# Mixture-of-experts tile pipeline: number of tiles run by the gather, transpose, two layers and scatter on all engines

A Trainium2 kernel in raw Bass, reviewed for correctness before it was run.

## The reference

~~~python
import numpy as np
import jax
import jax.numpy as jnp
def _softmax(x, axis=-1):
    return jax.nn.softmax(x, axis=axis)
def _gelu(x):
    return jax.nn.gelu(x, approximate=True)
def _silu(x):
    return jax.nn.silu(x)
def _sigmoid(x):
    return jax.nn.sigmoid(x)
def _layernorm(x, axis=-1, eps=1e-05):
    m = jnp.mean(x, axis=axis, keepdims=True)
    v = jnp.var(x, axis=axis, keepdims=True)
    return (x - m) / jnp.sqrt(v + eps)
def _scatter_add(tgt, idx, src, axis=0):
    return tgt.at[idx].add(src)
def _segment_sum(src, seg, n):
    return jax.ops.segment_sum(src, seg, n)
kernel_name = 'mk_xattn_ffn_d1_seqx_r8_5f9640'
def setup_inputs(seed: int=0):
    np.random.seed(seed)
    _w = jnp.asarray
    def _rec_inputs():
        import jax
        import jax.numpy as jnp
        _rk = jax.random.key(seed)
        x = -0.000125 + 0.9999 * jax.random.normal(jax.random.fold_in(_rk, 1), (64, 128, 128), jnp.float32)
        _lenS = 128 - jax.random.randint(jax.random.fold_in(_rk, 7), (64,), 0, max(1, 128 // 4) + 1, jnp.int32)
        _lenS2 = 77 - jax.random.randint(jax.random.fold_in(_rk, 8), (64,), 0, max(1, 77 // 4) + 1, jnp.int32)
        _ctx_768P = jax.random.normal(jax.random.fold_in(_rk, 11), (64, 16, 96), jnp.float32)
        _ctx_768c = jax.random.dirichlet(jax.random.fold_in(_rk, 511), 0.3 * jnp.ones((16,), jnp.float32), (64, 77))
        _ctx_768t = jnp.einsum('bsk,bkd->bsd', _ctx_768c, _ctx_768P)
        _ctx_768t = _ctx_768t * jax.lax.rsqrt(jnp.mean(jnp.square(_ctx_768t)) + 1e-12) * 0.953939
        ctx_768 = -7.36909e-05 + 0.999899 * (_ctx_768t + 0.3 * jax.random.normal(jax.random.fold_in(_rk, 611), (64, 77, 96), jnp.float32))
        return (x, ctx_768)
    x, ctx_768 = _rec_inputs()
    def _L0_xattn_setup():
        import jax, jax.numpy as jnp
        import numpy as np
        import math
        E = 128
        EV = 128
        FFN = 512
        DINO = 96
        B, S, P = (64, 64, 32)
        def bitnet_linear(x, W, b):
            w_scale = jnp.maximum(jnp.mean(jnp.abs(W)), 1e-05)
            qW = jnp.sign(W) * (jnp.abs(W) > 0.5 * w_scale).astype(W.dtype)
            i_scale = jnp.maximum(jnp.max(jnp.abs(x)), 1e-08) / 127.0
            qx = jnp.clip(jnp.round(x / i_scale), -128.0, 127.0)
            out = jnp.einsum('...i,oi->...o', qx, qW) * (w_scale * i_scale)
            return out + b
        key = jax.random.key(seed)
        ks = iter(jax.random.split(key, 32))
        def lin_w(fin, fout):
            return jax.random.normal(next(ks), (fout, fin), jnp.float32) * math.sqrt(2.0 / fin)
        return {'text_embeddings': jax.random.normal(next(ks), (B, S, E), jnp.float32), 'dinov2_features': jax.random.normal(next(ks), (B, P, DINO), jnp.float32), 'W_d2v': lin_w(DINO, EV), 'b_d2v': jnp.zeros((EV,), jnp.float32), 'W_img': lin_w(EV, E), 'b_img': jnp.zeros((E,), jnp.float32), 'W_txt': lin_w(E, E), 'b_txt': jnp.zeros((E,), jnp.float32), 'W_att0': lin_w(E, E // 2), 'b_att0': jnp.zeros((E // 2,), jnp.float32), 'W_att1': lin_w(E, E // 2), 'b_att1': jnp.zeros((E // 2,), jnp.float32), 'W_f1': lin_w(2 * E, FFN), 'b_f1': jnp.zeros((FFN,), jnp.float32), 'W_f2': lin_w(FFN, E), 'b_f2': jnp.zeros((E,), jnp.float32)}
    _L0_xattn_all = _L0_xattn_setup()
    _L0_xattn_in = {k: v for k, v in _L0_xattn_all.items() if k in ('W_d2v', 'b_d2v', 'W_img', 'b_img', 'W_txt', 'b_txt', 'W_att0', 'b_att0', 'W_att1', 'b_att1', 'W_f1', 'b_f1', 'W_f2', 'b_f2')}
    del _L0_xattn_all
    def _L0_ffn_setup():
        import math
        import jax, jax.numpy as jnp
        import numpy as np
        D_MODEL = 128
        D_FF = 512
        N_EXPERTS = 8
        CAPACITY_FACTOR = 1.25
        L, B = (64, 8)
        def _route(tokens, router_w):
            T = tokens.shape[0]
            E = router_w.shape[0]
            capacity = int(math.ceil(T / E * CAPACITY_FACTOR))
            logits = tokens @ router_w.T
            probs = jax.nn.softmax(logits, axis=-1)
            top1_idx = jnp.argmax(probs, axis=-1)
            top1_prob = jnp.max(probs, axis=-1)
            order = jnp.lexsort((-top1_prob, top1_idx))
            sorted_e = top1_idx[order]
            counts = jnp.bincount(top1_idx, length=E)
            start = jnp.cumsum(counts) - counts
            pos_in_group = jnp.arange(T) - start[sorted_e]
            keep_sorted = pos_in_group < capacity
            keep = jnp.zeros((T,), bool).at[order].set(keep_sorted)
            return jnp.where(keep, top1_idx, 0).astype(jnp.int32)
        key = jax.random.key(seed)
        ks = jax.random.split(key, 6)
        s_in = 1.0 / math.sqrt(D_MODEL)
        s_ff = 1.0 / math.sqrt(D_FF)
        return {'x': jax.random.normal(ks[0], (L, B, D_MODEL), dtype=jnp.float32), 'router_w': jax.random.uniform(ks[1], (N_EXPERTS, D_MODEL), minval=-s_in, maxval=s_in), 'W1': jax.random.uniform(ks[2], (N_EXPERTS, D_MODEL, D_FF), minval=-s_in, maxval=s_in), 'b1': jax.random.uniform(ks[3], (N_EXPERTS, D_FF), minval=-s_in, maxval=s_in), 'W2': jax.random.uniform(ks[4], (N_EXPERTS, D_FF, D_MODEL), minval=-s_ff, maxval=s_ff), 'b2': jax.random.uniform(ks[5], (N_EXPERTS, D_MODEL), minval=-s_ff, maxval=s_ff)}
    _L0_ffn_all = _L0_ffn_setup()
    _L0_ffn_in = {k: v for k, v in _L0_ffn_all.items() if k in ('router_w', 'W1', 'b1', 'W2', 'b2')}
    del _L0_ffn_all
    return {'x': x, 'ctx_768': ctx_768, 'L0_xattn_W_d2v': _L0_xattn_in['W_d2v'], 'L0_xattn_b_d2v': _L0_xattn_in['b_d2v'], 'L0_xattn_W_img': _L0_xattn_in['W_img'], 'L0_xattn_b_img': _L0_xattn_in['b_img'], 'L0_xattn_W_txt': _L0_xattn_in['W_txt'], 'L0_xattn_b_txt': _L0_xattn_in['b_txt'], 'L0_xattn_W_att0': _L0_xattn_in['W_att0'], 'L0_xattn_b_att0': _L0_xattn_in['b_att0'], 'L0_xattn_W_att1': _L0_xattn_in['W_att1'], 'L0_xattn_b_att1': _L0_xattn_in['b_att1'], 'L0_xattn_W_f1': _L0_xattn_in['W_f1'], 'L0_xattn_b_f1': _L0_xattn_in['b_f1'], 'L0_xattn_W_f2': _L0_xattn_in['W_f2'], 'L0_xattn_b_f2': _L0_xattn_in['b_f2'], 'L0_ffn_router_w': _L0_ffn_in['router_w'], 'L0_ffn_W1': _L0_ffn_in['W1'], 'L0_ffn_b1': _L0_ffn_in['b1'], 'L0_ffn_W2': _L0_ffn_in['W2'], 'L0_ffn_b2': _L0_ffn_in['b2']}
def reference(x, ctx_768, L0_xattn_W_d2v, L0_xattn_b_d2v, L0_xattn_W_img, L0_xattn_b_img, L0_xattn_W_txt, L0_xattn_b_txt, L0_xattn_W_att0, L0_xattn_b_att0, L0_xattn_W_att1, L0_xattn_b_att1, L0_xattn_W_f1, L0_xattn_b_f1, L0_xattn_W_f2, L0_xattn_b_f2, L0_ffn_router_w, L0_ffn_W1, L0_ffn_b1, L0_ffn_W2, L0_ffn_b2):
    import jax
    import jax.numpy as jnp
    def _L0_xattn_ref(text_embeddings, dinov2_features, W_d2v, b_d2v, W_img, b_img, W_txt, b_txt, W_att0, b_att0, W_att1, b_att1, W_f1, b_f1, W_f2, b_f2):
        import jax, jax.numpy as jnp
        import numpy as np
        import math
        E = 128
        EV = 128
        FFN = 512
        DINO = 96
        B, S, P = (64, 64, 32)
        def bitnet_linear(x, W, b):
            w_scale = jnp.maximum(jnp.mean(jnp.abs(W)), 1e-05)
            qW = jnp.sign(W) * (jnp.abs(W) > 0.5 * w_scale).astype(W.dtype)
            i_scale = jnp.maximum(jnp.max(jnp.abs(x)), 1e-08) / 127.0
            qx = jnp.clip(jnp.round(x / i_scale), -128.0, 127.0)
            out = jnp.einsum('...i,oi->...o', qx, qW) * (w_scale * i_scale)
            return out + b
        b, s, e = text_embeddings.shape
        vis = bitnet_linear(dinov2_features, W_d2v, b_d2v)
        image_embeds = bitnet_linear(vis, W_img, b_img)
        fused = bitnet_linear(text_embeddings, W_txt, b_txt)
        inv_sqrt_e = 1.0 / math.sqrt(e)
        for Wa, ba in ((W_att0, b_att0), (W_att1, b_att1)):
            kv = bitnet_linear(image_embeds, Wa, ba)
            k = jnp.concatenate([kv, kv], axis=-1)
            scores = jnp.einsum('bse,bpe->bsp', fused, k) * inv_sqrt_e
            attn = jax.nn.softmax(scores, axis=-1)
            fused = fused + 0.1 * jnp.einsum('bsp,bpe->bse', attn, k)
        avg_img = jnp.mean(image_embeds, axis=1, keepdims=True)
        concatenated = jnp.concatenate([fused, jnp.broadcast_to(avg_img, (b, s, e))], axis=-1)
        h = jax.nn.relu(bitnet_linear(concatenated, W_f1, b_f1))
        return bitnet_linear(h, W_f2, b_f2)
    def _L0_ffn_ref(x, router_w, W1, b1, W2, b2):
        import math
        import jax, jax.numpy as jnp
        import numpy as np
        D_MODEL = 128
        D_FF = 512
        N_EXPERTS = 8
        CAPACITY_FACTOR = 1.25
        L, B = (64, 8)
        def _route(tokens, router_w):
            T = tokens.shape[0]
            E = router_w.shape[0]
            capacity = int(math.ceil(T / E * CAPACITY_FACTOR))
            logits = tokens @ router_w.T
            probs = jax.nn.softmax(logits, axis=-1)
            top1_idx = jnp.argmax(probs, axis=-1)
            top1_prob = jnp.max(probs, axis=-1)
            order = jnp.lexsort((-top1_prob, top1_idx))
            sorted_e = top1_idx[order]
            counts = jnp.bincount(top1_idx, length=E)
            start = jnp.cumsum(counts) - counts
            pos_in_group = jnp.arange(T) - start[sorted_e]
            keep_sorted = pos_in_group < capacity
            keep = jnp.zeros((T,), bool).at[order].set(keep_sorted)
            return jnp.where(keep, top1_idx, 0).astype(jnp.int32)
        Lx, Bx, D = x.shape
        T = Lx * Bx
        E = router_w.shape[0]
        tokens = x.reshape(T, D)
        final_e = _route(tokens, router_w)
        out = jnp.zeros_like(tokens)
        for e in range(E):
            h = jax.nn.relu(tokens @ W1[e] + b1[e])
            y = h @ W2[e] + b2[e]
            out = out + jnp.where((final_e == e)[:, None], y, 0.0)
        return out.reshape(Lx, Bx, D)
    x = x + _L0_xattn_ref(_layernorm(x, axis=-1), ctx_768, L0_xattn_W_d2v, L0_xattn_b_d2v, L0_xattn_W_img, L0_xattn_b_img, L0_xattn_W_txt, L0_xattn_b_txt, L0_xattn_W_att0, L0_xattn_b_att0, L0_xattn_W_att1, L0_xattn_b_att1, L0_xattn_W_f1, L0_xattn_b_f1, L0_xattn_W_f2, L0_xattn_b_f2)
    x = x + _L0_ffn_ref(_layernorm(x, axis=-1), L0_ffn_router_w, L0_ffn_W1, L0_ffn_b1, L0_ffn_W2, L0_ffn_b2)
    return x
_drawn_inputs = setup_inputs
def setup_inputs(seed=0):
    import zlib
    import numpy as np
    out = dict(_drawn_inputs(seed))
    spreads = {'L0_xattn_b_d2v': (0.0, 0.1),
     'L0_xattn_b_img': (0.0, 0.1),
     'L0_xattn_b_txt': (0.0, 0.1),
     'L0_xattn_b_att0': (0.0, 0.1),
     'L0_xattn_b_att1': (0.0, 0.269),
     'L0_xattn_b_f1': (0.0, 0.1),
     'L0_xattn_b_f2': (0.0, 0.1)}
    factors = {'L0_ffn_b1': 3.039}
    for name, (base, spread) in spreads.items():
        noise = np.random.default_rng([zlib.crc32(name.encode()), seed]).standard_normal(out[name].shape)
        drawn = base * np.exp(spread * noise) if base else spread * noise
        out[name] = jnp.asarray(drawn.astype(out[name].dtype))
    for name, factor in factors.items():
        out[name] = (out[name] * factor).astype(out[name].dtype)
    return out
~~~

## The kernel before

This version passed the check below.

Parts that the change does not touch are left out, as marked.

~~~python
from contextlib import ExitStack
import numpy as np
import concourse.bass as bass
from concourse import mybir
F32 = mybir.dt.float32
BF16 = mybir.dt.bfloat16
I32 = mybir.dt.int32
I16 = mybir.dt.int16
ALU = mybir.AluOpType
ACT = mybir.ActivationFunctionType
AX = mybir.AxisListType.X
P = 128
B = 64
S = 128
E = 128
CT = 77
DC = 96
KV = 64
FF = 512
NC = FF // P
NX = 8
T = B * S
GB = 4
G = B // GB
GT = GB * S
GC = GB * CT
CP = 112
CJ = B * CT // CP
CAP = int(np.ceil(T / NX * 1.25))
NT = T // P + NX
RING = 12
DEPTH = 4
COPY = 6
LAG = 10
NQ = CJ // 4
QC = 4 * CP
NP = 4
PC = B * CT // NP
XP = 8
OWN = (0, 3, 6)
VG = 10
GR = 4
XW = E + 2
MAGIC = 12582912.0
EPS = 1e-5
LEVELS = 7
HALF = 4 ** LEVELS
HT = 16
FAR = 32768
WIDTHS = (DC, E, E, E, E, NC * 2 * E, FF)
COUNTS = (E * DC, E * E, E * E, KV * E, KV * E, FF * 2 * E, E * FF)
D2V, IMG, TXT, ATT0, ATT1, F1, F2 = range(7)
NSMALL = 7 + NC + 3
Q_CTX, Q_VIS, Q_IMG, Q_X, Q_CAT, Q_H = range(6)
def wait(eng, sem, value):
    if not isinstance(value, int) or value > 0:
        eng.wait_ge(sem, value)
def wait_alone(eng, sem, value, passed):
    if not isinstance(value, int) or value > 0:
        eng.wait_ge(sem, value)
        eng.sem_inc(passed, 1)
def for_loop(eng, start, end, body):
    with eng.Fori(start, end) as i:
        body(i)
class Chain:
    def __init__(self, eng, sem):
        self.eng, self.sem, self.base, self.count = eng, sem, 0, 0
    def link(self, ins):
        ins.then_inc(self.sem, 1)
        self.count += 1
    def join(self):
        self.eng.wait_ge(self.sem, self.base + self.count)
    def loop(self, start, end, per, body):
        first = self.base + self.count
        with self.eng.Fori(start, end) as i:
            self.base, self.count = (i - start) * per + first, 0
            body(i)
            assert self.count == per, self.count
        self.base, self.count = first + (end - start) * per, 0
def xattn_moe(nc, x, ctx_in, weights, biases, router_w, W1, b1, W2, b2, out):
    rows = nc.dram_tensor("token_rows", (T, XW), F32).ap()
    with ExitStack() as stack:
        def sb(name, shape, dtype=F32):
            return stack.enter_context(nc.sbuf_tensor(name, shape, dtype))
        def sem(name):
            return stack.enter_context(nc.semaphore(name))
        psum = stack.enter_context(nc.psum_tensor("psum", [P, 8, 512], F32))
        ident = sb("ident", [P, P])
        ident_b = sb("ident_b", [P, P], BF16)
        ones = sb("ones", [P, P])
        ones_b = sb("ones_b", [P, P], BF16)
        not_before_b = sb("not_before_b", [P, P], BF16)
        same_expert = sb("same_expert", [P, P])
        magic = sb("magic", [P, 1])
# ... lines 95 to 300 left out
        s_y = sem("result_ready")
        s_o = [sem(f"scattered{n}") for n in range(RING)]
        s_prep = sem("tile_prepared")
        s_gt = sem("gathered_transposed")
# ... lines 305 to 313 left out
        WOFF = [sum(WIDTHS[:k]) for k in range(7)]
# ... lines 315 to 338 left out
        def _(sp):
# ... lines 340 to 359 left out
            rows_t = rows.rearrange("(t p) w -> p t w", p=P)
            with sp.Fori(0, G) as i:
                sp.wait_ge(s_xn2, i + 1)
                sp.dma_start(rows_t[:, bass.ds(i * GB, GB), :], xall[:, bass.ds(i * GB, GB), :]).then_inc(s_rows, 16)
# ... lines 364 to 370 left out
        def _(pool):
# ... lines 372 to 432 left out
            def norm(l, i, n):
                pool.wait_ge(s_r[l], i + 1)
                pr = prob[l][n % 2]
                pool.tensor_tensor(pr, pr, arec[:, l, :].unsqueeze(2).to_broadcast([P, GB, CT]), ALU.mult
                                   ).then_inc(s_p[l], 1)
            def residual(i):
                xr = xall[:, bass.ds(i * GB, GB), 0:E]
                pool.tensor_tensor(xr, xr, bf2[:, :].unsqueeze(1).to_broadcast([P, GB, E]), ALU.add).then_inc(s_res, 1)
            def step(t, n, last):
                if last < G:
                    norm(0, t, n)
                if 2 <= last < G + 2:
                    norm(1, t - 2, n + 2)
                if last < G:
                    residual(t)
            pool.wait_ge(s_small, 16 * NSMALL)
            pool.wait_ge(s_amax, Q_X + 1)
            attention_steps(lambda a, b, body: for_loop(pool, a, b, body), step)
            def normalise(i):
                xr = xall[:, bass.ds(i * GB, GB), :]
                wait_alone(pool, s_rs, i + 1, s_passed)
                wait_alone(pool, s_x2t, i, s_passed)
                pool.tensor_tensor(xs[:, :, :], xr[:, :, 0:E], xr[:, :, E:E + 1].to_broadcast([P, GB, E]), ALU.subtract
                                   ).then_inc(s_xm2, 1)
                wait_alone(pool, s_xm2, i + 1, s_passed)
                pool.tensor_tensor(xs[:, :, :], xs[:, :, :], xr[:, :, E + 1:E + 2].to_broadcast([P, GB, E]), ALU.mult
                                   ).then_inc(s_xn2, 1)
            def step(t, n, last):
                if 3 <= last < G + 3:
                    normalise(t - 3)
            hidden_steps(lambda a, b, body: for_loop(pool, a, b, body), step)
            for i in range(B // HT):
                pool.wait_ge(s_ht, i + 1)
                t = slice(i * HT, (i + 1) * HT)
                pool.tensor_tensor(hot_tile[:, t, 1, :], hot[:, t, :],
                                   turn_no[:, t].unsqueeze(2).to_broadcast([P, HT, NT]), ALU.mult).then_inc(s_hu, 1)
            out_rows = out.rearrange("b s e -> (b s) e")
            pool.wait_ge(s_idx, 3)
            pool.wait_ge(s_rows, 16 * G)
            def take_indices(r, n, mine, all_, moved, copied):
                for k in range(COPY):
                    wait_alone(pool, moved[n + k], r * 16, s_passed)
                pool.tensor_copy(mine[:, n:n + COPY], all_[:, bass.ds(r * RING + n, COPY)]).then_inc(copied, 1)
                wait_alone(pool, copied, r * (RING // COPY) + (n // COPY + 1), s_passed)
            def gather(r, n):
                if n % COPY == 0:
                    take_indices(r, n, idx_in, src_of, s_g, s_ixi)
                wait_alone(pool, s_prep, (r - 1) * RING + (n + 1), s_passed)
                pool.indirect_dma_start(xg[n], None, rows, bass.IndirectOffsetOnAxis(ap=idx_in[:, n:n + 1], axis=0)
                                        ).then_inc(s_g[n], 16)
            def scatter(r, n):
                if n % COPY == 0:
                    take_indices(r, n, idx_out, dst_of, s_o, s_ixo)
                wait_alone(pool, s_y, r * RING + (n + 1), s_passed)
                pool.indirect_dma_start(out_rows, bass.IndirectOffsetOnAxis(ap=idx_out[:, n:n + 1], axis=0), y[n], None,
                                        bounds_check=T - 1, oob_is_err=False).then_inc(s_o[n], 16)
            def both(r, n):
                gather(r, n)
                scatter(r + (n - LAG) // RING, (n - LAG) % RING)
            for a in range(LAG):
                gather(a // RING, a % RING)
            for a in range(LAG, 2 * RING):
                both(a // RING, a % RING)
            with pool.Fori(2, NT // RING) as r:
                for n in range(RING):
                    both(r, n)
            for a in range(NT - LAG, NT):
                scatter(a // RING, a % RING)
            for n in range(RING):
                pool.wait_ge(s_o[n], 16 * (NT // RING))
        @block.scalar
        def _(act):
            def linear(src_bank, dst, k, b):
                return act.activation(dst, src_bank, ACT.Identity, bias=bcol[:, b:b + 1], scale=scale[:, k:k + 1])
            for k in range(5):
                act.dma_start(wslice(wraw, k), weights[k]).then_inc(s_w, 16)
            act.dma_start(wslice(wraw, F1).rearrange("p (c i) -> p c i", c=NC),
                          weights[F1].rearrange("(c p) i -> p c i", p=P)).then_inc(s_w, 16)
            act.dma_start(wslice(wraw, F2), weights[F2]).then_inc(s_w, 16)
            def scale_up(dst, src, k, done):
                act.activation(dst, src, ACT.Identity, bias=magic[0:dst.shape[0], :],
                               scale=inv[0:dst.shape[0], k:k + 1]).then_inc(done, 1)
            act.wait_ge(s_const, 14)
            act.wait_ge(s_inv, Q_CTX + 1)
            w = CJ * DC // NP
            for n in range(NP):
                v = ctx_raw[0:CP, w * n:w * n + w]
                scale_up(v, v, Q_CTX, s_fs)
            act.wait_ge(s_wtr, 1)
            act.copy(wT[0:DC, 0:P], bank_b(0)[0:DC, 0:P]).then_inc(s_wT, 1)
            act.copy(wT[:, P:3 * P], bank_b(0)[:, P:3 * P]).then_inc(s_wT, 1)
            act.copy(attT[:, :, :, :], bank_b(0)[:, 3 * P:4 * P].rearrange("p (l k) -> p l k", l=2)
                     .unsqueeze(2).to_broadcast([P, 2, 2, KV])).then_inc(s_wT, 1)
            act.wait_ge(s_wtr, 2)
            act.copy(f1T[:, :, :], bank_b(1).rearrange("p (h f) -> p h f", h=2)).then_inc(s_wT, 1)
            act.wait_ge(s_wtr, 3)
            act.copy(f2T[:, :, :], bank_b(2)[:, 0:FF].rearrange("p (c d) -> p c d", c=NC)).then_inc(s_wT, 1)
            act.wait_ge(s_wtr, 4)
            act.copy(small_wT[:, :], bank(7, NX + NX * NC)).then_inc(s_wT, 1)
            qa_v = qa[0:DC, :].rearrange("d (p j) -> d j p", j=CJ)
            for k in range(NQ):
                act.wait_ge(s_tr, k + 1)
                act.copy(qa_v[:, 4 * k:4 * k + 4, :], bank_b(3 + k % 2)[0:DC, 0:QC].rearrange("d (j p) -> d j p", j=4)
                         ).then_inc(s_trc, 1)
            def linears(first, k):
                for n in range(NQ):
                    act.wait_ge(s_mm, first + n + 1)
                    linear(bank(5 + (first + n) % 2, QC), feat[:, QC * n:QC * n + QC], k, k).then_inc(s_mmc, 1)
            act.wait_ge(s_small, 16 * NSMALL)
            act.wait_ge(s_sc, 1)
            linears(0, D2V)
            act.wait_ge(s_var, 1)
            act.activation(tmp[:, 3, :], tmp[:, 2, :], ACT.Sqrt).then_inc(s_std, 1)
            act.wait_ge(s_inv, Q_VIS + 1)
            for n in range(NP):
                scale_up(scaled[:, PC * n:PC * n + PC], feat[:, PC * n:PC * n + PC], Q_VIS, s_fs)
            act.wait_ge(s_sc, 2)
            linears(NQ, IMG)
            act.wait_ge(s_inv, Q_IMG + 1)
            for n in range(NP):
                scale_up(scaled[:, PC * n:PC * n + PC], feat[:, PC * n:PC * n + PC], Q_IMG, s_fs)
            def scale_tokens(k, done):
                act.wait_ge(s_inv, k + 1)
                w = T // XP
                for n in range(XP):
                    if n not in OWN:
                        scale_up(big[:, w * n:w * n + w], big[:, w * n:w * n + w], k, done)
            act.activation(warm[:, :], magic[0:1, :], ACT.Exp, scale=0.0)
            scale_tokens(Q_X, s_xs)
            w = T // XP
            for n in range(XP // 2):
                act.wait_ge(s_tr, NQ + n + 1)
                act.copy(xqT[:, w * n:w * n + w], bank_b(n)).then_inc(s_trc, 1)
# ... lines 566 to 602 left out
                if last < G:
                    key_tokens(t, n)
            act.wait_ge(s_sc, 4)
            operands(0, 0)
            attention_steps(lambda a, b, body: for_loop(act, a, b, body), step)
            scale_tokens(Q_CAT, s_cs)
            with act.Fori(0, G // 2) as r:
                for n in range(2):
                    for pair in range(2):
                        act.wait_ge(s_h, (r * 2 + n) * 2 + (pair + 1))
                        act.copy(hint[pair][:, bass.ds(r * 2 + n, 1), :, :].rearrange("p g c n -> p (g c) n"),
                                 psum[:, 4 * n + 2 * pair:4 * n + 2 * pair + 2, :]).then_inc(s_hcp, 1)
            act.wait_ge(s_sc, 6)
            def relu(i, n, c):
                products = hint[c // 2][:, bass.ds(i, 1), c % 2, :].rearrange("p g n -> p (g n)")
                act.activation(u[n][:, c, :], products, ACT.Relu, bias=h_bias[:, c:c + 1], scale=h_scale[:, :]
                               ).then_inc(s_relu, 1)
            def sqrt2(i):
                act.wait_ge(s_var2, i + 1)
                act.activation(tmp[:, 3, 0:GB], tmp[:, 2, 0:GB], ACT.Sqrt).then_inc(s_std2, 1)
            def x2T_out(i):
                act.wait_ge(s_x2t, i + 1)
                wait(act, s_lg, i)
                act.copy(xsT, bank(5)).then_inc(s_x2c, 1)
            def step(t, n, last):
                if 3 <= last < G + 3:
                    sqrt2(t - 3)
                if last < G - 1:
                    wait(act, s_hq, t)
                    for c in range(NC // 2):
                        relu(t + 1, 1 - n, c)
                if 4 <= last:
                    x2T_out(t - 4)
                if last < G - 1:
                    for c in range(NC // 2, NC):
                        relu(t + 1, 1 - n, c)
            hidden_steps(lambda a, b, body: for_loop(act, a, b, body), step)
            act.wait_ge(s_d, 1)
            act.activation(route(0), route(0), ACT.Exp).then_inc(s_ex, 1)
            for i in range(B // HT):
                act.wait_ge(s_ht, i + 1)
                act.activation(hot_tile[:, i * HT:(i + 1) * HT, 0, :], hot[:, i * HT:(i + 1) * HT, :], ACT.Copy,
                               scale=part_no[:, :]).then_inc(s_hp, 1)
            def gathered_out(a, n):
                act.wait_ge(s_gt, a + 1)
                wait(act, s_l1, a - (DEPTH - 1))
                act.copy(gT[n % DEPTH], bank(n % 2, P)).then_inc(s_gc, 1)
            def hidden_out(a, n):
                act.wait_ge(s_l1, a + 1)
                wait(act, s_l2, a - (DEPTH - 1))
                for c in range(NC - 1):
                    m = act.activation(hT[n % DEPTH][:, P * c:P * c + P], bank(2 + n % 2)[:, P * c:P * c + P],
                                       ACT.Relu, bias=b1_now[n % DEPTH][:, c:c + 1])
                m.then_inc(s_hc, 1)
            gathered_out(0, 0)
            gathered_out(1, 1)
            for a in range(RING):
                gathered_out(a + 2, a + 2)
                hidden_out(a, a)
            with act.Fori(1, NT // RING - 1) as r:
                for n in range(RING):
                    gathered_out(r * RING + (n + 2), n + 2)
                    hidden_out(r * RING + n, n)
            for a in range(NT - RING, NT):
                if a + 2 < NT:
                    gathered_out(a + 2, a + 2)
                hidden_out(a, a)
        @block.tensor
        def _(pe):
            pe.sem_inc(s_trc, 2)
            pe.sem_inc(s_mmc, 2)
            def spread_max(k):
                pe.wait_ge(s_amax, k + 1)
                pe.transpose(psum[0:1, 7, 0:P], amax[:, k:k + 1], ident[:, :]).then_inc(s_grow, 1)
                pe.wait_ge(s_gm, k + 1)
                pe.matmul(psum[:, 7, P + k:P + k + 1], ones[0:1, :], gmax[0:1, k:k + 1],
                          start=True, stop=True).then_inc(s_gcol, 1)
            pe.wait_ge(s_const, 14)
            spread_max(Q_CTX)
            pe.wait_ge(s_wsum, 7)
            pe.matmul(bank(6, 7), ones[:, :], wsum[:, :], start=True, stop=True).then_inc(s_wtot, 1)
            pe.wait_ge(s_wq, 7)
            for k in (D2V, IMG, TXT):
                pe.transpose(bank_b(0)[0:WIDTHS[k], P * k:P * k + P], wslice(wq, k), ident_b[:, :])
            pe.transpose(bank_b(0)[:, 3 * P:3 * P + KV], wslice(wq, ATT0), ident_b[0:KV, 0:KV])
            pe.transpose(bank_b(0)[:, 3 * P + KV:4 * P], wslice(wq, ATT1), ident_b[0:KV, 0:KV]).then_inc(s_wtr, 1)
            f1q = wslice(wq, F1).rearrange("p (c h i) -> p c h i", c=NC, h=2)
            for c in range(NC):
                for h in range(2):
                    m = pe.transpose(bank_b(1)[:, h * FF + c * P:h * FF + c * P + P], f1q[:, c, h, :], ident_b[:, :])
            m.then_inc(s_wtr, 1)
            f2q = wslice(wq, F2).rearrange("p (c i) -> p c i", c=NC)
            for c in range(NC):
                m = pe.transpose(bank_b(2)[:, c * P:c * P + P], f2q[:, c, :], ident_b[:, :])
            m.then_inc(s_wtr, 1)
            pe.wait_ge(s_small, 16 * NSMALL)
            pe.wait_ge(s_inv, Q_CTX + 1)
            pe.transpose(bank(7, NX + NX * NC), small_w[:, :], ident[0:NX + NX * NC, 0:NX + NX * NC]).then_inc(s_wtr, 1)
            cq = ctx_q.rearrange("p (j d) -> p j d", j=CJ)
            for k in range(NQ):
                pe.wait_ge(s_trc, k + 1)
                pe.wait_ge(s_cq, (4 * k + 3) * NP // CJ + 1)
                for j in range(4):
                    m = pe.transpose(bank_b(3 + k % 2)[0:DC, CP * j:CP * j + CP], cq[:, 4 * k + j, :],
                                     ident_b[0:CP, 0:CP])
                m.then_inc(s_tr, 1)
            def linears(first, w, src, pieces=None):
                for n in range(NQ):
                    pe.wait_ge(s_mmc, first + n + 1)
                    if pieces is not None:
                        pe.wait_ge(pieces, (QC * n + QC - 1) // PC + 1)
                    pe.matmul(bank(5 + (first + n) % 2, QC), w, src[:, QC * n:QC * n + QC],
                              start=True, stop=True).then_inc(s_mm, 1)
            pe.wait_ge(s_wT, 6)
            pe.wait_ge(s_trc, NQ + 2)
            linears(0, wT[0:DC, 0:P], qa[0:DC, :])
            spread_max(Q_VIS)
            linears(NQ, wT[:, P:2 * P], qb, s_vq)
            spread_max(Q_IMG)
            spread_max(Q_X)
            pe.wait_ge(s_trc, NQ + 2)
            pe.wait_ge(s_mmc, 2 * NQ + 2)
            w = T // XP
            for n in range(XP):
                pe.wait_ge(s_xq, n + 1)
                for j in range(B // XP):
                    m = pe.transpose(bank_b(n)[:, P * j:P * j + P], tok_b[:, w * n + P * j:w * n + P * j + P],
                                     ident_b[:, :])
# ... lines 731 to 809 left out
            def hidden_chunks(i, n, r):
                if n == 0:
                    pe.wait_ge(s_catq, r + 2)
                for pair in range(2):
                    pe.wait_ge(s_hcp, i * 2 + (pair + 1))
                    hidden(i, 2 * pair, 4 * n + 2 * pair)
                    hidden(i, 2 * pair + 1, 4 * n + 2 * pair + 1).then_inc(s_h, 1)
            with pe.Fori(0, G // 2) as r:
                for n in range(2):
                    hidden_chunks(r * 2 + n, n, r)
# ... lines 820 to 851 left out
            m.then_inc(s_vt, 1)
            with pe.Fori(0, 2 * LEVELS) as k:
                pe.wait_ge(s_cnt, k + 1)
                pe.matmul(bank(1, 3), same_expert[:, :], cnt[:, :], start=True, stop=True).then_inc(s_cnt2, 1)
            pe.wait_ge(s_thr, 1)
            pe.transpose(psum[0:1, 2, 0:P], thr[:, :], ident[:, :]).then_inc(s_thr_r, 1)
            pe.wait_ge(s_thr_c, 1)
            pe.matmul(bank(3, NX), ones[0:1, :], t64[0][0:1, 0:NX], start=True, stop=True).then_inc(s_thr_s, 1)
            above, ties, final = (tok_b[:, n * 512:(n + 1) * 512] for n in range(3))
            pe.wait_ge(s_ms, 1)
            pe.matmul(bank(4), ones_b[:, :], above, start=True, stop=True)
            pe.matmul(bank(5), ones_b[:, :], ties, start=True, stop=True)
            pe.matmul(bank(6), not_before_b[:, :], ties, start=True, stop=True).then_inc(s_ps, 1)
            pe.wait_ge(s_ms, 2)
            pe.matmul(bank(0), ones_b[:, :], final, start=True, stop=True)
            pe.matmul(bank(1), not_before_b[:, :], final, start=True, stop=True).then_inc(s_ps, 1)
            def place(i):
                pe.wait_ge(s_hr, i + 1)
                pe.wait_ge(s_hp, i + 1)
                pe.wait_ge(s_hu, i + 1)
                rows_, tiles = hot_row[:, i * HT:(i + 1) * HT, :], hot_tile[:, i * HT:(i + 1) * HT, :, :]
                for t in range(HT):
                    m = pe.matmul(bank(2, 2 * NT), rows_[:, t, :], tiles[:, t, :, :].rearrange("p a c -> p (a c)"),
                                  start=i == 0 and t == 0, stop=i == B // HT - 1 and t == HT - 1)
                m.then_inc(s_inv_mm, 1)
            for i in range(B // HT):
                place(i)
            pe.wait_ge(s_idx, 3)
            pe.wait_ge(s_moe, 16 * 10)
            def turn_rows(a, n):
                pe.wait_ge(s_prep, a + 1)
                wait(pe, s_gc, a - 1)
                pe.transpose(bank(n % 2, P), gn[n % DEPTH], ident[:, :]).then_inc(s_gt, 1)
            def layer1(a, n):
                pe.wait_ge(s_gc, a + 1)
                wait(pe, s_hc, a - 1)
                wait(pe, s_hd, a - 1)
                for c in range(NC):
                    dst = bank(2 + n % 2)[:, P * c:P * c + P] if c < NC - 1 else bank(6 + n % 2, P)
                    m = pe.matmul(dst, w1_now[n % DEPTH][:, P * c:P * c + P], gT[n % DEPTH], start=True, stop=True)
                m.then_inc(s_l1, 1)
            def layer2(a, n):
                e = pe.value_load(expert_of[0:1, bass.ds(a, 1)], min_val=0, max_val=NX - 1)
                pe.wait_ge(s_hc, a + 1)
                pe.wait_ge(s_hd, a + 1)
                wait(pe, s_y, a - 1)
                for c in range(NC):
                    m = pe.matmul(bank(4 + n % 2, E), hT[n % DEPTH][:, P * c:P * c + P],
                                  w2s[:, bass.ds(e, 1), c, :].rearrange("p e d -> p (e d)"),
                                  start=(c == 0), stop=(c == NC - 1))
                m.then_inc(s_l2, 1)
            turn_rows(0, 0)
            turn_rows(1, 1)
            for a in range(RING):
                turn_rows(a + 2, a + 2)
                layer1(a, a)
                if a >= 2:
                    layer2(a - 2, a - 2)
            with pe.Fori(1, NT // RING - 1) as r:
                for n in range(RING):
                    turn_rows(r * RING + (n + 2), n + 2)
                    layer1(r * RING + n, n)
                    layer2(r * RING + (n - 2), n - 2)
            for a in range(NT - RING, NT + 2):
                if a + 2 < NT:
                    turn_rows(a + 2, a + 2)
                if a < NT:
                    layer1(a, a)
                layer2(a - 2, a - 2)
        @block.vector
        def _(dve):
            ch = Chain(dve, s_dve)
            def do(ins):
                ch.link(ins)
                ch.join()
            def global_scale(k, uses, meanwhile=(None, None)):
                if meanwhile[0]:
                    meanwhile[0]()
                dve.wait_ge(s_grow, k + 1)
                dve.tensor_reduce(gmax[0:1, k:k + 1], psum[0:1, 7, 0:P], AX, ALU.max).then_inc(s_gm, 1)
                if meanwhile[1]:
                    meanwhile[1]()
                dve.wait_ge(s_gcol, k + 1)
                do(dve.tensor_scalar(iscale[:, k:k + 1], psum[:, 7, P + k:P + k + 1], 1e-8, 1.0 / 127.0,
                                     ALU.max, ALU.mult))
                dve.reciprocal(inv[:, k:k + 1], iscale[:, k:k + 1]).then_inc(s_inv, 1)
                for w in uses:
                    ins = dve.tensor_tensor(scale[:, w:w + 1], ws[:, w:w + 1], iscale[:, k:k + 1], ALU.mult)
                    if w == uses[-1]:
                        ins.then_inc(s_sc, 1)
            def layer_norm_steps(st, mean, n, ready, count, done):
                me, m2e, mo, m2o = (st[:, :, j] for j in (1, 2, 4, 5))
                a, b_, v = tmp[:, 0, 0:n], tmp[:, 1, 0:n], tmp[:, 2, 0:n]
                def sums():
                    dve.wait_ge(ready, count)
                    ch.link(dve.tensor_tensor(a, me, mo, ALU.add))
                    ch.link(dve.tensor_tensor(b_, me, mo, ALU.subtract))
                    ch.link(dve.tensor_tensor(v, m2e, m2o, ALU.add))
                def square():
                    ch.join()
                    dve.tensor_scalar(mean, a, 0.5, None, ALU.mult).then_inc(s_mean, 1)
                    ch.link(dve.tensor_tensor(b_, b_, b_, ALU.mult))
                def combine():
                    ch.join()
                    ch.link(dve.scalar_tensor_tensor(v, b_, float(E) / 4, v, ALU.mult, ALU.add))
                def finish():
                    ch.join()
                    dve.tensor_scalar(v, v, 1.0 / E, EPS, ALU.mult, ALU.add).then_inc(done, 1)
                return sums, square, combine, finish
            w = CJ * DC // NP
            dve.wait_ge(s_const, 12)
            for n in range(NP):
                dve.wait_ge(s_ctx[n], 16)
                ch.link(dve.tensor_reduce(part[0:CP, 0, n:n + 1], ctx_raw[0:CP, w * n:w * n + w], AX, ALU.max,
                                          apply_absolute_value=True))
            ch.join()
            dve.tensor_reduce(amax[0:CP, Q_CTX:Q_CTX + 1], part[0:CP, 0, 0:NP], AX, ALU.max).then_inc(s_amax, 1)
            def weight_sums():
                dve.wait_ge(s_w, 16 * 7)
                for k in range(7):
                    rows_ = KV if k in (ATT0, ATT1) else P
                    dve.tensor_reduce(wsum[0:rows_, k:k + 1], wslice(wraw, k), AX, ALU.add,
                                      apply_absolute_value=True).then_inc(s_wsum, 1)
            global_scale(Q_CTX, [], (None, weight_sums))
            dve.wait_ge(s_wtot, 1)
            do(dve.tensor_tensor(ws[:, :], bank(6, 7), inv_counts[:, :], ALU.mult))
            do(dve.tensor_scalar(ws[:, :], ws[:, :], 1e-5, None, ALU.max))
            dve.tensor_tensor(scale[:, D2V:D2V + 1], ws[:, D2V:D2V + 1], iscale[:, Q_CTX:Q_CTX + 1], ALU.mult
                              ).then_inc(s_sc, 1)
            ch.link(dve.tensor_scalar(wlim[:, 0, :], ws[:, :], 0.5, None, ALU.mult))
# ... lines 982 to 1130 left out
            quantise_tokens(Q_CAT, s_cs, s_catq)
            with dve.Fori(0, G) as i:
                for pair in range(2):
                    dve.wait_ge(s_hcp, i * 2 + (pair + 5))
# ... lines 1135 to 1289 left out
            ch.join()
            ch.link(dve.tensor_copy(t64[4][:, :], t64i[1][:, :]))
            ch.link(dve.tensor_copy(t64[5][:, :], t64i[2][:, :]))
            ch.join()
            def one_hots(i):
                t = slice(i * HT, (i + 1) * HT)
                dve.tensor_tensor(hot[:, t, :], tile_no_b[:, :].unsqueeze(1).to_broadcast([P, HT, NT]),
                                  t64[4][:, t].unsqueeze(2).to_broadcast([P, HT, NT]), ALU.is_equal).then_inc(s_ht, 1)
                dve.tensor_tensor(hot_row[:, t, :], row_no_b[:, :].unsqueeze(1).to_broadcast([P, HT, P]),
                                  t64[5][:, t].unsqueeze(2).to_broadcast([P, HT, P]), ALU.is_equal).then_inc(s_hr, 1)
            for i in range(B // HT):
                one_hots(i)
            m = big[0:1, 10 * 512:10 * 512 + NT * NX].rearrange("p (a e) -> p a e", e=NX)
            do(dve.tensor_tensor(m, tile_no[0:1, :].unsqueeze(2).to_broadcast([1, NT, NX]),
                                 n8[2][0:1, :].unsqueeze(1).to_broadcast([1, NT, NX]), ALU.is_ge))
            m2 = big[0:1, 12 * 512:12 * 512 + NT]
            do(dve.tensor_reduce(m2, m, AX, ALU.add))
            dve.tensor_scalar(expert_of[:, :], m2, float(NX - 1), None, ALU.min).then_inc(s_idx, 1)
            dve.wait_ge(s_inv_mm, B // HT)
            w = [big[:, (13 + j) * 512:(13 + j) * 512 + NT] for j in range(3)]
            do(dve.tensor_scalar(w[0], bank(2)[:, NT:2 * NT], float(P), -float(P), ALU.mult, ALU.add))
            do(dve.tensor_tensor(w[0], bank(2)[:, 0:NT], w[0], ALU.add))
            dve.tensor_scalar(src_of[:, :], w[0], 0.0, None, ALU.max).then_inc(s_idx, 1)
            do(dve.tensor_scalar(w[1], w[0], 0.0, float(FAR + P), ALU.is_lt, ALU.mult))
            dve.tensor_tensor(dst_of[:, :], w[0], w[1], ALU.add).then_inc(s_idx, 1)
            dve.wait_ge(s_moe, 16 * 10)
            dve.wait_ge(s_idx, 3)
            def prepare(a, n, turn_):
                e = dve.value_load(expert_of[0:1, bass.ds(a, 1)], min_val=0, max_val=NX - 1)
                k, m = n % RING, n % DEPTH
                wait(dve, s_l1, a - (DEPTH - 1))
                ch.link(dve.tensor_copy(w1_now[m], w1s[:, bass.ds(e, 1), :].rearrange("p e f -> p (e f)")))
                wait(dve, s_hc, a - (DEPTH - 1))
                wait(dve, s_hd, a - (DEPTH - 1))
                ch.link(dve.tensor_copy(b1_now[m][:, :], b1col[:, bass.ds(e, 1), :].rearrange("p e c -> p (e c)")))
                dve.wait_ge(s_g[k], turn_)
                wait(dve, s_o[k], turn_ - 16)
                ch.link(dve.tensor_tensor(y[k], xg[k][:, 0:E], b2bc[:, bass.ds(e * E, E)], ALU.add))
                dve.tensor_scalar(gn[m], xg[k][:, 0:E], xg[k][:, E:E + 1], xg[k][:, E + 1:E + 2],
                                  ALU.subtract, ALU.mult).then_inc(s_prep, 1)
                ch.join()
            def hidden_out(a, n):
                dve.wait_ge(s_l1, a + 1)
                wait(dve, s_l2, a - (DEPTH - 1))
                c = NC - 1
                dve.tensor_scalar(hT[n % DEPTH][:, P * c:P * c + P], bank(6 + n % 2, P),
                                  b1_now[n % DEPTH][:, c:c + 1], 0.0, ALU.add, ALU.max).then_inc(s_hd, 1)
            def result(a, n):
                dve.wait_ge(s_l2, a + 1)
                dve.tensor_tensor(y[n % RING], bank(4 + n % 2, E), y[n % RING], ALU.add).then_inc(s_y, 1)
            for a in range(3):
                prepare(a, a, 16)
            for a in range(RING):
                prepare(a + 3, a + 3, 16 * ((a + 3) // RING + 1))
                hidden_out(a, a)
                if a >= 2:
                    result(a - 2, a - 2)
            def body(r):
                for n in range(RING):
                    prepare(r * RING + (n + 3), n + 3, (r + ((n + 3) // RING + 1)) * 16)
                    hidden_out(r * RING + n, n)
                    result(r * RING + (n - 2), n - 2)
            ch.loop(1, NT // RING - 1, 3 * RING, body)
            for a in range(NT - RING, NT + 2):
                if a + 3 < NT:
                    prepare(a + 3, a + 3, 16 * ((a + 3) // RING + 1))
                if a < NT:
                    hidden_out(a, a)
                result(a - 2, a - 2)
_WEIGHTS = ["d2v", "img", "txt", "att0", "att1", "f1", "f2"]
def kernel(**inputs):
    import concourse.bacc as _bacc
    from concourse.bass_utils import run_bass_kernel_spmd as _run
    nc = _bacc.Bacc("TRN2", target_bir_lowering=False, num_devices=1)
    arrays = {}
    def given(name):
        a = np.ascontiguousarray(inputs[name])
        arrays[f"in_{name}"] = a
        return nc.dram_tensor(f"in_{name}", a.shape, mybir.dt.from_np(a.dtype), kind="ExternalInput").ap()
    args = [given("x"), given("ctx_768"), [given(f"L0_xattn_W_{w}") for w in _WEIGHTS],
            [given(f"L0_xattn_b_{w}") for w in _WEIGHTS], given("L0_ffn_router_w"), given("L0_ffn_W1"),
            given("L0_ffn_b1"), given("L0_ffn_W2"), given("L0_ffn_b2")]
    out = nc.dram_tensor("out_0", (B, S, E), F32, kind="ExternalOutput").ap()
    xattn_moe(nc, *args, out)
    r = _run(nc, [arrays], core_ids=[0])
    return r.results[0]["out_0"]
~~~

## The change

The expert stage packs 8192 tokens into 128-row tiles, each belonging to one of eight experts, and had room for 72 tiles. Counts that sum to 64 full tiles can need at most 71 rounded-up tiles, so the last tile is always padding. The change names that bound `USED = NT - 1` and stops every engine's tail at 71 tiles. On the Pool queue the last ring turn leaves the hardware loop, is unrolled for 11 tiles, and the closing waits are adjusted per ring slot.

~~~diff
--- before.py
+++ after.py
@@ -27,8 +27,9 @@
 CP = 112
 CJ = B * CT // CP
 CAP = int(np.ceil(T / NX * 1.25))
 NT = T // P + NX
+USED = NT - 1
 RING = 12
 DEPTH = 4
 COPY = 6
 LAG = 10
@@ -492,15 +493,17 @@
             for a in range(LAG):
                 gather(a // RING, a % RING)
             for a in range(LAG, 2 * RING):
                 both(a // RING, a % RING)
-            with pool.Fori(2, NT // RING) as r:
+            with pool.Fori(2, NT // RING - 1) as r:
                 for n in range(RING):
                     both(r, n)
-            for a in range(NT - LAG, NT):
+            for a in range(NT - RING, USED):
+                both(a // RING, a % RING)
+            for a in range(USED - LAG, USED):
                 scatter(a // RING, a % RING)
             for n in range(RING):
-                pool.wait_ge(s_o[n], 16 * (NT // RING))
+                pool.wait_ge(s_o[n], 16 * ((USED - 1 - n) // RING + 1))
         @block.scalar
         def _(act):
             def linear(src_bank, dst, k, b):
                 return act.activation(dst, src_bank, ACT.Identity, bias=bcol[:, b:b + 1], scale=scale[:, k:k + 1])
@@ -662,10 +665,10 @@
             with act.Fori(1, NT // RING - 1) as r:
                 for n in range(RING):
                     gathered_out(r * RING + (n + 2), n + 2)
                     hidden_out(r * RING + n, n)
-            for a in range(NT - RING, NT):
-                if a + 2 < NT:
+            for a in range(NT - RING, USED):
+                if a + 2 < USED:
                     gathered_out(a + 2, a + 2)
                 hidden_out(a, a)
         @block.tensor
         def _(pe):
@@ -911,12 +914,12 @@
                 for n in range(RING):
                     turn_rows(r * RING + (n + 2), n + 2)
                     layer1(r * RING + n, n)
                     layer2(r * RING + (n - 2), n - 2)
-            for a in range(NT - RING, NT + 2):
-                if a + 2 < NT:
+            for a in range(NT - RING, USED + 2):
+                if a + 2 < USED:
                     turn_rows(a + 2, a + 2)
-                if a < NT:
+                if a < USED:
                     layer1(a, a)
                 layer2(a - 2, a - 2)
         @block.vector
         def _(dve):
@@ -1349,12 +1352,12 @@
                     prepare(r * RING + (n + 3), n + 3, (r + ((n + 3) // RING + 1)) * 16)
                     hidden_out(r * RING + n, n)
                     result(r * RING + (n - 2), n - 2)
             ch.loop(1, NT // RING - 1, 3 * RING, body)
-            for a in range(NT - RING, NT + 2):
-                if a + 3 < NT:
+            for a in range(NT - RING, USED + 2):
+                if a + 3 < USED:
                     prepare(a + 3, a + 3, 16 * ((a + 3) // RING + 1))
-                if a < NT:
+                if a < USED:
                     hidden_out(a, a)
                 result(a - 2, a - 2)
 _WEIGHTS = ["d2v", "img", "txt", "att0", "att1", "f1", "f2"]
 def kernel(**inputs):
~~~

## The check

The check is the build for the chip, then a run in the instruction-level simulator with its race detector on. The run must end, and the outputs must be finite and agree with the reference within bounds. The ways it can end:

A. it passes
B. a data race: two accesses to the same memory (SBUF, PSUM or DRAM) that nothing orders, a PSUM bank conflict among them
C. a semaphore race: a wait that different increments can meet, or an increment or clear that is not ordered with a wait and can change what the wait sees
D. deadlock or hang: instructions wait on each other for ever, whether the build finds the cycle, the simulator stops, or the run times out
E. NaN or inf turns up in an output or on the way
F. wrong values: finite, but they differ from the reference by more than the check allows
G. a read of memory that was never written or still holds another tile's data, or an access out of bounds
H. the build refuses the kernel: no space, an operand or instruction that the hardware rules do not allow, or a check of the builder such as low-precision accumulation
I. the chip stops the program with an error

## The review, before the run

Constants: T = 8192, NT = 72, USED = 71, RING = 12, DEPTH = 4, COPY = 6, LAG = 10, NT // RING = 6.

**Is tile 71 always empty?** This claim carries the change. Dropped tokens go to expert 0, so the eight counts still sum to 64·128. If any remainder is nonzero, the remainders sum to at least 128. The floors then sum to at most 63, and adding at most 8 partial tiles gives 71. If all remainders are zero, 64 tiles suffice. Even a "floor plus one" layout reaches 72 only when every count is a multiple of 128. The routing lines that compute tile starts are not shown, so this place deserves the least trust. The visible lines agree with it: an empty slot gives `w[0]` = -128, so `src_of` is 0 and `dst_of` is 32768. That exceeds `bounds_check=T - 1`, so a padding tile never wrote output.

**Pool coverage.** The prologue gathers 0..23. `pool.Fori(2, NT // RING - 1)` covers r = 2, 3, 4, so tiles 24..59. The new `range(NT - RING, USED)` covers 60..70.
- The scatter in `both` trails by ten. At a = 60 it is (4, 2), tile 50. At a = 70 it is (5, 0), tile 60.
- `range(USED - LAG, USED)` then scatters 61..70, with no gap and no repeat.

**Index copies.** The gather copies at (5, 0) and (5, 6). The second waits for `s_g[6..11]` ≥ 80, which gathers up to tile 59 supply. The scatter copies at (5, 0) and (5, 6) wait for `s_o` ≥ 80, which five scatters per slot supply. `s_ixi` and `s_ixo` both end at 12, matching `5 * 2 + 2`. Column 71 of `src_of` and `dst_of` is copied but not used; both tiles are written over all NT columns.

**Closing waits.** `16 * ((USED - 1 - n) // RING + 1)` is 96 for n = 0..10 and 80 for n = 11. Slot 11 serves tiles 11, 23, 35, 47 and 59, so 80 is exact. The old constant 96 would have hung on slot 11.

**DVE.** `prepare` covers 0..2, 3..14, 15..62 in the loop, then 63..70. `hidden_out` covers 0..70. `result` covers 0..9, 10..57, 58..70. The last `prepare` waits for `s_g[10]` ≥ 96, which six gathers meet. `Chain.loop` still has 36 links per trip, and its base is a plain integer afterwards.

**PE.** `turn_rows` covers 0..13, 14..61, 62..70. `layer1` covers 0..70. `layer2` covers 0..9, 10..57, 58..70.

**ACT.** `gathered_out` covers 0..13, 14..61, 62..70. `hidden_out` covers 0..70. So `s_prep`, `s_gt`, `s_gc`, `s_l1`, `s_hc`, `s_hd`, `s_l2` and `s_y` all end at 71, and no wait asks for more.

**Deadlock.** `scatter(a - 10)` needs `result(a - 10)`. DVE runs that after `prepare(a - 5)`, whose gather was issued five steps earlier and whose `s_o` wait concerns tile a - 17. In the drain, all gathers to 70 are issued before scatter 61. No cycle appears.

**Reuse in flight.** `xg[n]` is refilled only after `s_prep` of the tile 12 earlier. `y[n]` is rewritten only after `s_o[k]` ≥ `turn_ - 16`. The dropped `prepare(71)` had waited for `s_o[11]` ≥ 80. That level is still awaited by `take_indices` at scatter 66 and by the final loop. PSUM banks keep their parity because the tail passes n = a, and the DEPTH = 4 and RING = 12 phases agree.

**Shapes and build.** The unrolled calls use integer arguments as the existing prologue does, including `bass.ds` with integers. No tile or semaphore is added. Numerics of the remaining tiles are untouched.

Chances: A 94%, B 1%, C 1%, D 1%, E 0.3%, F 1.5%, G 0.5%, H 0.5%, I 0.2%.

Forecast: A

## The result

The version passed the check.

## Which parts matter

Each of these was run through the same check:

- the change without its part at lines 496 to 502 (from `with pool.Fori(2, NT // RING) as r:`) of the kernel before: deadlocked ("DeadlockException: Deadlock detected! / simulate(): machine quiescent with 5 timeline(s) still parked — deadlock: /   core 0 I-1101: parked on SemWait { wait: SyncWait { sync_type: semaphore, id: 231, ant_name: Some("result_ready"), wait_mode: sem_ge_imm, wait_value: Some(72), wait_reg: None }, receive_overhead_ns: 8 }")
- the change without its part at lines 666 to 667 (from `for a in range(NT - RING, NT):`) of the kernel before: deadlocked ("DeadlockException: Deadlock detected! / simulate(): machine quiescent with 7 timeline(s) still parked — deadlock: /   core 0 I-1266: parked on SemWait { wait: SyncWait { sync_type: semaphore, id: 231, ant_name: Some("result_ready"), wait_mode: sem_ge_imm, wait_value: Some(70), wait_reg: None }, receive_overhead_ns: 8 }")

## Why

The pass rests on two things: tile 71 carries no token, and every engine stops after the same tile.

**Tile 71 is padding.** The counts sum to 8192, which is 64 · 128. With any nonzero remainder the floors sum to at most 63, and eight rounded-up experts need at most 71 tiles. With none, 64 suffice. The lines that compute expert starts are left out, so that layout is taken as contiguous and rounded up.

The printed lines fit. An unplaced slot gives `w[0]` = -128, so `src_of` is 0 and `dst_of` is -128 + 32896 = 32768. `bounds_check=T - 1` with `oob_is_err=False` drops that row. Among the printed lines only `scatter` writes `out_rows`. A real token in tile 71 would therefore leave an output row without its result, and the pass shows none for the checked inputs.

**The semaphore totals agree at 71.** Each stage adds one per tile to `s_prep`, `s_gt`, `s_gc`, `s_l1`, `s_hc`, `s_hd`, `s_l2` and `s_y`. No wait may ask for 72.

Two runs show what happens when one engine keeps the old length.

- **Pool part left out.** Pool still runs `scatter` for tile 71, at r = 5, n = 11. It waits for `s_y` ≥ 5·12 + 12 = 72. DVE has finished after `result(70)`, leaving `s_y` at 71. The tool prints `result_ready` with `wait_value: Some(72)`, which matches.
- **ACT part left out.** In the tail at a = 69, ACT calls `gathered_out(71, 71)` before `hidden_out(69, 69)`. It waits for `s_gt` ≥ 72, and PE supplies 71. So `s_hc` stays at 69. PE then stops in `layer2(69)`, which needs `s_hc` ≥ 70. DVE stops in `result(69)`, which needs `s_l2` ≥ 70. `s_y` stays at 69, and Pool's scatter of tile 69 waits for 70. The tool prints `wait_value: Some(70)`. By this count the printed waiter is Pool, but the holder is ACT.

The PE and DVE parts were not left out in any run. By count, PE's old tail would stop in `turn_rows(71, 71)` on `s_prep` ≥ 72. DVE's old tail would stop in `prepare(71, …)` on `s_g[11]` ≥ 96, where Pool supplies 5 · 16 = 80. Both are not run.

**Closing waits.** `16 * ((USED - 1 - n) // RING + 1)` gives 96 for n = 0..10 and 80 for n = 11. Slot 11 serves tiles 11, 23, 35, 47 and 59, so 80 is its full count. Keeping `16 * (NT // RING)` with the shorter tail would wait for 96 for ever. That slip is not run on its own, because the Pool part holds both edits and its run stopped earlier, at tile 71.

**Pool tail.** `Fori(2, 5)` gathers 24..59, `range(NT - RING, USED)` gathers 60..70, and `both` scatters 50..60 behind it. `range(USED - LAG, USED)` scatters 61..70. Starting that last loop at `NT - LAG` would skip tile 61 (not run).

**Reuse.** Tail tiles keep their phases, since `n % DEPTH`, `n % RING` and `n % 2` come from the tile number. `y[k]` is rewritten only after `wait(dve, s_o[k], turn_ - 16)`, unchanged. The race detector raised nothing.

Open: routings other than the checked one, the hidden layout lines, and whether the kernel became faster.

## On a chip

The simulator pass shows neither the time saved nor behaviour on silicon, and no chip run is shown. The code waits per ring slot for whole multiples of 16, which the Trainium skill's page "DMA: Bandwidth & Descriptors" gives as the point at which a transfer's data has landed, provided that no second transfer in flight shares the semaphore. The dropping of out-of-range rows through `bounds_check` rests on the code alone.

## The review in hindsight

The forecast of A was right. The deciding step was the stage-by-stage coverage ending in "all end at 71, and no wait asks for more". The two leave-out runs confirm it: one engine at the old length brings a wait that the 71-tile totals cannot feed.

The argument that remainders sum to at least 128 settled the arithmetic of the bound. The review said openly that the tile-start lines are left out and marked that place as least trusted, which was fair.

The remark that the old constant 96 "would have hung on slot 11" is correct by count, but the run without the Pool part does not test it. Pool parked earlier there, on `result_ready` ≥ 72 in the scatter of tile 71.

## What to carry to other kernels

When a pipeline spread over several engines loses its last item, recount every stage's increments and every wait for the new total. One engine left at the old length was enough to deadlock in both runs. The printed waiter may be several stages away from the holder: without the ACT part, Pool's wait for 70 leads back, by count, through DVE and PE to an ACT wait for tile 71. In a ring, work out the final wait of each slot separately when the item count is no longer a multiple of the ring.
